# A change to a kernel

A Trainium2 kernel in raw Bass for eight cores. Each change is traced through the code before it is run; then its result is given, and at the end why.

## The inputs

From the reference program:

~~~python
kernel_name = 'mk_recurrent_d1_jaxref_1024_5ef590'
def setup_inputs(seed: int = 0):
    np.random.seed(seed)
    _w = jnp.asarray
    def _L0_attn_setup():
        import jax, jax.numpy as jnp
        import numpy as np
        B, L, D = (32, 2048, 1024)
        key = jax.random.key(seed)
        ks = jax.random.split(key, 6)
        x = jax.random.normal(ks[0], (B, L, D), dtype=jnp.float32)
        lam0 = jax.random.uniform(ks[1], (D,), minval=0.7, maxval=0.9, dtype=jnp.float32)
        lambda_log = jnp.log(lam0)
        gamma = jnp.ones((D,), dtype=jnp.float32)
        scale = 1.0 / np.sqrt(D)
        W_in = jax.random.normal(ks[2], (D, D), dtype=jnp.float32) * scale
        b_in = jnp.zeros((D,), dtype=jnp.float32)
        W_out = jax.random.normal(ks[3], (D, D), dtype=jnp.float32) * scale
        b_out = jnp.zeros((D,), dtype=jnp.float32)
        return {'x': x, 'lambda_log': lambda_log, 'gamma': gamma, 'W_in': W_in, 'b_in': b_in, 'W_out': W_out, 'b_out': b_out}
    _L0_attn_in = _L0_attn_setup()
    def _L0_ffn_setup():
        import jax, jax.numpy as jnp
        import numpy as np
        DIM = 1024
        HIDDEN = 3072
        SCALE = 1.0 / 127.0
        def _dequant(w_int, dtype):
            return w_int.astype(dtype) * jnp.asarray(SCALE, dtype)
        key = jax.random.key(seed)
        k_x, k_g, k_u, k_d = jax.random.split(key, 4)
        x = jax.random.normal(k_x, (4, 2048, DIM), dtype=jnp.float32)
        w_gate = jax.random.randint(k_g, (HIDDEN, DIM), -127, 128, dtype=jnp.int32)
        w_up = jax.random.randint(k_u, (HIDDEN, DIM), -127, 128, dtype=jnp.int32)
        w_down = jax.random.randint(k_d, (DIM, HIDDEN), -127, 128, dtype=jnp.int32)
        return {'x': x, 'w_gate': w_gate, 'w_up': w_up, 'w_down': w_down}
    _L0_ffn_in = _L0_ffn_setup()
    _d = {
        "L0_attn_x": _L0_attn_in["x"],
        "L0_attn_lambda_log": _L0_attn_in["lambda_log"],
        "L0_attn_gamma": _L0_attn_in["gamma"],
        "L0_attn_W_in": _L0_attn_in["W_in"],
        "L0_attn_b_in": _L0_attn_in["b_in"],
        "L0_attn_W_out": _L0_attn_in["W_out"],
        "L0_attn_b_out": _L0_attn_in["b_out"],
        "L0_ffn_w_gate": _L0_ffn_in["w_gate"],
        "L0_ffn_w_up": _L0_ffn_in["w_up"],
        "L0_ffn_w_down": _L0_ffn_in["w_down"],
    }
    _x0 = _d["L0_attn_x"]
    _d["L0_attn_x"] = jax.random.normal(jax.random.fold_in(jax.random.key(seed), 1), (2, 16384, 1024), dtype=_x0.dtype)
    del _x0
    return _d
~~~

## The kernel

This version passes the check below. Lines that stand in the diff are not repeated here, as marked.

~~~python
import contextlib
import numpy as np
import ml_dtypes
import concourse.bass as bass
import concourse.mybir as mybir
from concourse.bass_utils import run_bass_kernel_spmd
F32 = mybir.dt.float32
F16 = mybir.dt.float16
BF16 = mybir.dt.bfloat16
AF = mybir.ActivationFunctionType
ALU = mybir.AluOpType
D = 1024
H = 3072
T = 512
# ... lines 15 to 40 stand in the diff
    out_h = nc.dram_tensor("out", [NT * T, D], F32, kind="ExternalOutput").ap()
    ctx = contextlib.ExitStack()
# ... lines 43 to 61 stand in the diff
    sq6 = sb("sq6", [128, 6], F32)
    rstd6 = sb("rstd6", [128, 6], F32)
    negmr6 = sb("negmr6", [128, 6], F32)
    lam_sb = sb("lam_sb", [128, NK], F32)
    ll_sb = sb("ll_sb", [128, NK], F32)
    gam_sb = sb("gam_sb", [128, NK], F32)
    bin_sb = sb("bin_sb", [128, NK], F32)
    bgam_sb = sb("bgam_sb", [128, NK], F32)
    mask_sb = sb("mask_sb", [128, 1], F32)
    ident_sb = sb("ident_sb", [128, 128], F16)
    eps_sb = sb("eps_sb", [128, 1], F32)
    dummy_sb = sb("dummy_sb", [128, 1], F32)
    xw = xbuf[0]
    xnw = xbuf[0][:, 2 * D:3 * D].bitcast(F16)
    xnwT = s_sb[:, 0:NK * WARM].bitcast(F16)
    guw = s_sb[:, NK * WARM:2 * NK * WARM]
    pb = [ctx.enter_context(nc.psum_tensor(f"pb{i}", [128, 512], F32))
          for i in range(8)]
    pbh = [p[:, :].bitcast(F16) for p in pb]
    sem = lambda name: ctx.enter_context(nc.semaphore(name))
# ... lines 82 to 108 stand in the diff
    n_carry = lambda k: k + 1
    def width(k):
        return WARM if k == 0 else T
    def wait_x(eng, k):
        if k == 0:
            eng.wait_ge(s_xw, 16)
        elif k >= 2:
            eng.wait_ge(s_x[k % 2], 16 * (k // 2))
    def x_src(k):
        r0 = WARM + (k - 1) * T
        return xe[r0:r0 + T, :].rearrange("(j p) c -> p j c", p=128)
    def x_dst(k):
        return xbuf[k % 2][:, :].rearrange("p (j c) -> p j c", c=D)
    def tensor_prog(eng):
        def transpose_first():
            for j in range(4):
# ... lines 125 to 149 stand in the diff
                elif k == 1:
# ... lines 151 to 200 stand in the diff
                    eng.wait_ge(s_sev, n_s(k, b - 2))
                for kc in range(NK):
                    if b == 0:
                        eng.wait_ge(s_scan, n_u(k, kc))
                    ins = eng.matmul(
                        pb[b % 2][:, 0:512],
                        hTb[:, kc * T + m * 128:kc * T + m * 128 + 128],
                        woutT[:, kc * D + n * 512:kc * D + n * 512 + 512],
                        start=(kc == 0), stop=(kc == NK - 1))
                ins.then_inc(s_s, 1)
        def down(k, b):
            m, n = b // 2, b % 2
            if k >= 2:
                eng.wait_ge(s_dsilu, n_b(k - 1, b))
            if b < 2:
                eng.wait_ge(s_sev, n_s(k, 6 + b))
            for c in range(NHC):
# ... lines 218 to 242 stand in the diff
    def scalar_prog(eng):
        def sqrt(k, j, w):
            eng.wait_ge(s_aggr, n_stat(k, j))
            if k >= 2:
                eng.wait_ge(s_rstd, n_stat(k, j) - 1)
            a = 4 if k == 0 else j
            eng.activation(sq6[:, a:a + w], mv[:, 2 * a + 1:2 * (a + w):2], AF.Sqrt,
                           bias=eps_sb[:, 0:1]).then_inc(s_sqrt, 1)
        def ln_apply(k, j):
            eng.wait_ge(s_rstd, n_stat(k, j))
            if k == 1:
                eng.wait_ge(s_x1[j], 16)
            else:
                wait_x(eng, k)
            if k >= 2:
                eng.wait_ge(s_sev, n_s(k - 1, 2 * j + 1))
            a = 4 + j if k == 0 else j
            dst = xnw if k == 0 else xnb
            eng.activation(
                dst[:, j * D:(j + 1) * D], xbuf[k % 2][:, j * D:(j + 1) * D],
                AF.Identity, bias=negmr6[:, a:a + 1],
# ... lines 264 to 279 stand in the diff
            dst = guw if k == 0 else guT
# ... lines 281 to 316 stand in the diff
        eng.activation(dummy_sb[:, :], eps_sb[:, :], AF.Silu)
        tr_evict()
# ... lines 319 to 336 stand in the diff
                sqrt(k + 1, 0, 4)
                for j in range(4):
                    ln_apply(k + 1, j)
                    transpose(k + 1, j)
            eng.activation(dummy_sb[:, :], eps_sb[:, :], AF.Silu)
# ... lines 342 to 353 stand in the diff
            eng.drain()
            for i in range(w):
                ins = eng.bn_aggr(mv[:, 2 * (a + i):2 * (a + i) + 2],
                                  st[:, (j + i) * 12:(j + i + 1) * 12])
            ins.then_inc(s_aggr, 1)
        def rstd(k, j, w):
            a = 4 if k == 0 else j
            eng.wait_ge(s_sqrt, n_stat(k, j))
            eng.reciprocal(rstd6[:, a:a + w], sq6[:, a:a + w])
            eng.drain()
            eng.scalar_tensor_tensor(
                negmr6[:, a:a + w], mv[:, 2 * a:2 * (a + w):2], -1.0,
                rstd6[:, a:a + w], ALU.mult, ALU.mult).then_inc(s_rstd, 1)
# ... lines 367 to 373 stand in the diff
            eng.wait_ge(s_gu, n_u(k, ec))
            init = 0.0 if k == 0 else carry[:, ec:ec + 1]
            eng.tensor_tensor_scan(
                buf[:, ec * tw:(ec + 1) * tw],
                lam_sb[:, ec:ec + 1].broadcast_to([128, tw]),
                buf[:, ec * tw:(ec + 1) * tw],
                init, ALU.mult, ALU.add).then_inc(s_scan, 1)
        def save_carry(k):
            tw = width(k)
            buf = guw if k == 0 else guT[:, :]
            last = buf.rearrange("p (e t) -> p e t", t=tw)[:, :, tw - 1]
            eng.drain()
            if k == 0:
                eng.tensor_scalar_mul(carry[:, :], last, mask_sb[:, 0:1]).then_inc(s_carry, 1)
# ... lines 388 to 399 stand in the diff
            eng.wait_ge(s_r, n_r(k, m))
            eng.tensor_tensor(
                s_sb[:, m * D + n * 512:m * D + n * 512 + 512],
# ... lines 403 to 456 stand in the diff
                eng.drain()
                eng.tensor_add(xbuf[k % 2][:, blk], xbuf[k % 2][:, blk],
                               gslab[3][:, 256:512]).then_inc(s_comb_v, 1)
    def sync_prog(eng):
        for j in range(4):
# ... lines 462 to 473 stand in the diff
        eng.dma_start(out_h[rows, 0:512], xbuf[p][:, 3 * D:3 * D + 512]).then_inc(s_fin, 16)
        eng.wait_ge(s_comb, n_b(NT, 7))
        eng.wait_ge(s_comb_v, 1)
# ... lines 477 to 490 stand in the diff
            i = BORD.index(b)
            w = 256 if k == NT and b == 7 else 512
            blk = slice(m * D + n * 512, m * D + n * 512 + w)
            eng.wait_ge(s_dsilu, n_b(k, b))
            eng.tensor_mul(gslab[i % 4][:, 0:w], gslab[i % 4][:, 0:w], s_sb[:, blk])
            eng.drain()
            eng.tensor_add(xbuf[p][:, blk], xbuf[p][:, blk],
                           gslab[i % 4][:, 0:w]).then_inc(s_comb, 1)
            eng.drain()
        for j in range(4):
            eng.wait_ge(s_x1[j], 16)
# ... lines 502 to 527 stand in the diff
        eng.wait_ge(s_out[0], 64 * (NT // 2) - 16)
        eng.wait_ge(s_out[1], 64 * (NT // 2))
    with nc.Block() as block:
        @block.tensor
        def _(eng):
            tensor_prog(eng)
        @block.vector
        def _(eng):
            vector_prog(eng)
        @block.scalar
        def _(eng):
            scalar_prog(eng)
        @block.sync
        def _(eng):
            sync_prog(eng)
        @block.gpsimd
        def _(eng):
            gpsimd_prog(eng)
    ctx.close()
    return nc
def make_in_maps(inputs):
    x = np.ascontiguousarray(np.asarray(inputs["L0_attn_x"], dtype=np.float32))
    lam_log = np.asarray(inputs["L0_attn_lambda_log"], dtype=np.float32)
    gamma = np.asarray(inputs["L0_attn_gamma"], dtype=np.float32)
    w_in = np.asarray(inputs["L0_attn_W_in"], dtype=np.float32)
    b_in = np.asarray(inputs["L0_attn_b_in"], dtype=np.float32)
    w_out = np.asarray(inputs["L0_attn_W_out"], dtype=np.float32)
    b_out = np.asarray(inputs["L0_attn_b_out"], dtype=np.float32)
    wg = np.asarray(inputs["L0_ffn_w_gate"])
    wu = np.asarray(inputs["L0_ffn_w_up"])
    wd = np.asarray(inputs["L0_ffn_w_down"])
    def rows_of_partitions(w):
# ... lines 560 to 568 stand in the diff
        "wgu_t": np.ascontiguousarray(gu).astype(np.float16),
        "wd_t": rows_of_partitions(wd.T).astype(ml_dtypes.bfloat16),
        "ll": np.ascontiguousarray(lam_log.reshape(NK, 128).T),
        "gam": np.ascontiguousarray(gamma.reshape(NK, 128).T),
        "bin": np.ascontiguousarray(b_in.reshape(NK, 128).T),
        "bout": np.ascontiguousarray(b_out.reshape(1, D)),
        "ident": np.eye(128, dtype=np.float16),
        "epsv": np.full((128, 1), 1e-5, dtype=np.float32),
    }
    in_maps = []
    for core in range(8):
        b, q = core // 4, core % 4
        own = x[b, q * 4096:(q + 1) * 4096, :]
        if q > 0:
            warm = x[b, q * 4096 - WARM: q * 4096, :]
            mask = np.ones((128, 1), dtype=np.float32)
        else:
            warm = x[b, 0:WARM, :]
            mask = np.zeros((128, 1), dtype=np.float32)
        m = dict(shared)
        m["xe"] = np.ascontiguousarray(np.concatenate([warm, own], axis=0))
        m["mask"] = mask
        in_maps.append(m)
    return in_maps
def kernel(**inputs):
    nc = build_nc()
    in_maps = make_in_maps(inputs)
    res = run_bass_kernel_spmd(nc, in_maps, core_ids=list(range(8)))
    out = np.empty((2, 16384, D), dtype=np.float32)
    for core in range(8):
        b, q = core // 4, core % 4
        out[b, q * 4096:(q + 1) * 4096, :] = res.results[core]["out"]
    return out
~~~

## The check

Each version is built for the chip and then run in the instruction-level simulator with its race detector on. The run must end, and the outputs must be finite and agree with the reference within bounds. A version can fail by a data race, a semaphore race, a deadlock, NaN or inf, wrong values, a read of memory that it has not written, or a refusal by the build. The simulator fills memory that was never written with NaN and refuses most reads of bytes that still belong to an earlier tile.

## Change 1, to the kernel above

~~~diff
--- before.py
+++ after.py
@@ -15,26 +15,34 @@
 NT = 8
 NK = D // 128
 NHC = H // 128
-NGU = H // 256
+NG = H // 256
 WARM = 256
 QINV = 1.0 / 127.0
-NRING = 3
-NSETUP = 16 * 7
+NSETUP = 16 * 4
 BORD = (2, 3, 0, 1, 4, 5, 6, 7)
-C_WTR = 12
-C_WIN = 16
+G_WTR = 7
+G_WIN = 8
+A11, S2, S1, S3, A12, A22, S4 = range(7)
+A21 = S4
+SLOT = 2 * 4 * 128
+P1, P6, P5, P7, P2, P3, P4 = range(1, 8)
+G1, U1, G2, U2 = range(1, 5)
+D_U2, D_U4, D_C22, D_H11, D_C12, D_C21 = range(1, 7)
+A_P1, A_S11, A_S22, A_S12, A_S21 = range(1, 6)
+L_H22, L_H12, L_H21 = range(1, 4)
 def build_nc():
-    nc = bass.Bass("TRN2", target_bir_lowering=False)
+    nc = bass.Bass("TRN2", target_bir_lowering=False, dynamic_dma_scratch_size=2048)
     di = lambda name, sh, dt=F32: nc.dram_tensor(name, sh, dt, kind="ExternalInput").ap()
     xe = di("xe", [NT * T + WARM, D])
     win_t = di("win_t", [128, NK * D])
     wout_t = di("wout_t", [128, NK * D])
-    wgu_t = di("wgu_t", [NGU * 128, NK * 512], F16)
+    wgu_t = di("wgu_t", [NG * 128, 4 * SLOT], F16)
     wd_t = di("wd_t", [128, NHC * D], BF16)
     ll_h = di("ll", [128, NK])
     gam_h = di("gam", [128, NK])
     bin_h = di("bin", [128, NK])
     bout_h = di("bout", [1, D])
+    sums_h = nc.dram_tensor("sums", [NG * 128, 3 * SLOT], F16).ap()
     mask_h = di("mask", [128, 1])
     ident_h = di("ident", [128, 128], F16)
     eps_h = di("epsv", [128, 1])
@@ -43,19 +51,25 @@
     sb = lambda name, sh, dt: ctx.enter_context(nc.sbuf_tensor(name, sh, dt))
     winT = sb("winT", [128, NK * D], BF16)
     woutT = sb("woutT", [128, NK * D], BF16)
-    wgubuf = [sb(f"wgubuf{i}", [128, NK * 512], F16) for i in range(NRING)]
+    wbuf = [sb(f"wbuf{i}", [128, 7 * SLOT], F16) for i in range(2)]
     wdfull = sb("wdfull", [128, NHC * D], BF16)
     xbuf = [sb(f"xbuf{i}", [128, 4 * D], F32) for i in range(2)]
     xnb = sb("xnb", [128, 4 * D], F16)
     xnbT = sb("xnbT", [128, NK * T], F16)
+    tsum = sb("tsum", [128, 4 * 4 * 256], F16)
     guT = sb("guT", [128, NK * T], BF16)
     hTb = guT
     carry = sb("carry", [128, NK], F32)
     s_sb = sb("s_sb", [128, 4 * D], BF16)
     hbT = sb("hbT", [128, NHC * T], BF16)
-    siluT = [sb(f"siluT{i}", [128, T], BF16) for i in range(2)]
-    gslab = [sb(f"gslab{i}", [128, T], BF16) for i in range(4)]
-    boutb = sb("boutb", [128, D], F32)
+    silu = sb("silu", [128, 4 * 256], BF16)
+    pu = [sb(f"pu{i}", [128, 512], F32) for i in range(2)]
+    u4 = sb("u4", [128, 512], F32)
+    c22 = sb("c22", [128, 512], F32)
+    c12 = sb("c12", [128, 512], F32)
+    c21 = sb("c21", [128, 512], F32)
+    gslab = [c[:, :].bitcast(BF16)[:, i * 512:(i + 1) * 512] for c in (c22, c12) for i in range(2)]
+    boutb = sb("boutb", [128, D], BF16)
     stats = sb("stats", [128, 48], F32)
     statw = sb("statw", [128, 24], F32)
     mv = sb("mv", [128, 12], F32)
@@ -82,27 +96,42 @@
     s_x1 = [sem(f"s_x1_{j}") for j in range(4)]
     s_xw = sem("s_xw")
     s_x = [sem("s_x_even"), sem("s_x_odd")]
-    s_set, s_bout = sem("s_set"), sem("s_bout")
+    s_eps, s_id, s_set, s_bout = sem("s_eps"), sem("s_id"), sem("s_set"), sem("s_bout")
     s_win, s_wout = sem("s_win"), sem("s_wout")
     s_wd = [sem(f"s_wd{g}") for g in range(4)]
-    s_wgu = [sem(f"s_wgu{i}") for i in range(NRING)]
+    s_wa = [sem("s_wa_even"), sem("s_wa_odd")]
+    s_ws = [sem("s_ws_even"), sem("s_ws_odd")]
+    s_wb = [sem("s_wb_even"), sem("s_wb_odd")]
+    s_st = [sem("s_st_even"), sem("s_st_odd")]
+    s_p, s_d, s_a, s_l = sem("s_p"), sem("s_d"), sem("s_a"), sem("s_l")
+    s_sd, s_sp, s_s4, s_xt, s_t = sem("s_sd"), sem("s_sp"), sem("s_s4"), sem("s_xt"), sem("s_t")
     s_out = [sem("s_out_even"), sem("s_out_odd")]
     s_fin = sem("s_fin")
-    s_tr, s_u, s_gate, s_up = sem("s_tr"), sem("s_u"), sem("s_gate"), sem("s_up")
+    s_tr, s_u = sem("s_tr"), sem("s_u")
     s_s, s_down = sem("s_s"), sem("s_down")
     s_aggr, s_sqrt, s_rstd, s_ln = sem("s_aggr"), sem("s_sqrt"), sem("s_rstd"), sem("s_ln")
     s_lam, s_bgam, s_r = sem("s_lam"), sem("s_bgam"), sem("s_r")
-    s_xt = sem("s_xt")
     s_tev_a, s_tev_v = sem("s_tev_a"), sem("s_tev_v")
-    s_gu, s_gsilu, s_dsilu = sem("s_gu"), sem("s_gsilu"), sem("s_dsilu")
-    s_scan, s_carry, s_h, s_sev = sem("s_scan"), sem("s_carry"), sem("s_h"), sem("s_sev")
+    s_gu, s_dsilu = sem("s_gu"), sem("s_dsilu")
+    s_scan, s_carry, s_sev = sem("s_scan"), sem("s_carry"), sem("s_sev")
     s_comb, s_comb_v = sem("s_comb"), sem("s_comb_v")
     n_tr = lambda k, q: q + 1 if k == 1 else 5 + q
     n_tev = lambda k, i: i + 1 if k == 1 else 3
     n_ln = lambda k, j: j + 1 if k == 1 else 5 + j if k == 0 else 4 * k - 1 + j
     n_stat = lambda k, j: j + 1 if k == 1 else 5 if k == 0 else 4 + k
     n_u = lambda k, ec: 8 * k + ec + 1
-    n_c = lambda k, c: NHC * (k - 1) + c + 1
+    grp = lambda k, g: NG * (k - 1) + g
+    n_p = lambda G, i: 4 * G + i if G < NG else 4 * NG + 7 * (G - NG) + i
+    n_d = lambda G, i: 2 * G + i if G < NG else 2 * NG + 6 * (G - NG) + i
+    n_a = lambda G, i: 2 * G + i if G < NG else 2 * NG + 5 * (G - NG) + i
+    n_l = lambda G, i: 3 * (G - NG) + i
+    last_p = lambda G: n_p(G, U2 if G < NG else P4)
+    last_d = lambda G: n_d(G, 2 if G < NG else D_C21)
+    n_w = lambda G: 16 * (G // 2 + 1)
+    n_ws = lambda G: 16 * ((G - NG) // 2 + 1)
+    end = lambda k: grp(k, NG - 1)
+    def slot(G, i, n=1):
+        return wbuf[G % 2][:, i * SLOT:(i + n) * SLOT]
     n_s = lambda k, b: 8 * (k - 1) + b + 1
     n_r = lambda k, m: 4 * (k - 1) + m + 1
     n_b = lambda k, b: 8 * (k - 1) + BORD.index(b) + 1
@@ -125,25 +154,28 @@
                 eng.wait_ge(s_ln, n_ln(1, j))
                 for kc in range(NK):
                     ins = eng.transpose(
-                        pbh[kc // 2][:, (kc % 2) * T + j * 128:(kc % 2) * T + (j + 1) * 128],
+                        pbh[4 + kc // 2][:, (kc % 2) * T + j * 128:(kc % 2) * T + (j + 1) * 128],
                         xnb[:, j * D + kc * 128:j * D + (kc + 1) * 128],
                         ident_sb[:, :])
                     if j == 3 and kc % 2 == 1:
                         ins.then_inc(s_tr, 1)
         def transpose_warm():
             eng.wait_ge(s_ln, n_ln(0, 1))
+            eng.wait_ge(s_d, last_d(grp(1, G_WTR - 2)))
             for kc in range(NK):
                 for j in range(2):
                     ins = eng.transpose(
-                        pbh[kc // 4][:, (kc % 4) * WARM + j * 128:(kc % 4) * WARM + (j + 1) * 128],
+                        pbh[6 + kc // 4][:, (kc % 4) * WARM + j * 128:(kc % 4) * WARM + (j + 1) * 128],
                         xnw[:, j * D + kc * 128:j * D + (kc + 1) * 128],
                         ident_sb[:, :])
                 if kc % 4 == 3:
                     ins.then_inc(s_tr, 1)
         def project_in(k):
             tw = width(k)
+            b0 = 2 if k <= 1 else 4
             if k == 0:
                 eng.wait_ge(s_win, 16)
+                eng.wait_ge(s_d, last_d(grp(1, G_WIN - 2)))
             for ec in range(NK):
                 if ec >= 2:
                     eng.wait_ge(s_gu, n_u(k, ec - 2))
@@ -151,50 +183,88 @@
                     eng.wait_ge(s_gu, n_u(0, 6 + ec))
                 elif k >= 2:
                     eng.wait_ge(s_xt, 64 * (k - 1))
-                    eng.wait_ge(s_dsilu, n_b(k - 1, ec))
+                    eng.wait_ge(s_dsilu, n_b(k - 1, 4 + ec))
                 for kc in range(NK):
                     if ec == 0 and k == 0 and kc % 4 == 0:
                         eng.wait_ge(s_tev_v if kc else s_tev_a, n_tev(0, 0))
                     rhs = (xnwT[:, kc * WARM:(kc + 1) * WARM] if k == 0
                            else xnbT[:, kc * T:(kc + 1) * T])
                     ins = eng.matmul(
-                        pb[ec % 2][:, 0:tw],
+                        pb[b0 + ec % 2][:, 0:tw],
                         winT[:, kc * D + ec * 128:kc * D + ec * 128 + 128],
                         rhs, start=(kc == 0), stop=(kc == NK - 1))
                 ins.then_inc(s_u, 1)
-        def gate_up(k, c):
-            g, cc = c // 2, c % 2
-            G = (k - 1) * NGU + g
-            gb = 2 + 2 * cc
-            if cc == 0:
-                eng.wait_ge(s_wgu[G % NRING], 16 * (G // NRING + 1))
-            if c >= 2:
-                eng.wait_ge(s_gsilu, n_c(k, c - 2))
-            elif k >= 2:
-                eng.wait_ge(s_dsilu, n_b(k - 1, 3 if c == 0 else 5))
-            elif c == 0:
+        def plain_group(g):
+            G = grp(1, g)
+            bank = pb[4 * (G % 2):4 * (G % 2) + 4]
+            if g >= 2:
+                eng.wait_ge(s_d, last_d(G - 2))
+            elif g == 1:
                 eng.wait_ge(s_tev_a, n_tev(1, 1))
                 eng.wait_ge(s_tev_v, n_tev(1, 1))
-            for kc in range(NK):
-                ins = eng.matmul(
-                    pb[gb][:, 0:512],
-                    wgubuf[G % NRING][:, kc * 512 + cc * 128:kc * 512 + cc * 128 + 128],
-                    xnbT[:, kc * T:(kc + 1) * T],
-                    start=(kc == 0), stop=(kc == NK - 1))
-            ins.then_inc(s_gate, 1)
-            if c >= 2:
-                eng.wait_ge(s_h, n_c(k, c - 2))
-            for kc in range(NK):
-                ins = eng.matmul(
-                    pb[gb + 1][:, 0:512],
-                    wgubuf[G % NRING][:, kc * 512 + 256 + cc * 128:kc * 512 + 256 + cc * 128 + 128],
-                    xnbT[:, kc * T:(kc + 1) * T],
-                    start=(kc == 0), stop=(kc == NK - 1))
-            ins.then_inc(s_up, 1)
+            if g == G_WTR:
+                eng.wait_ge(s_tev_a, n_tev(0, 0))
+                eng.wait_ge(s_tev_v, n_tev(0, 0))
+            eng.wait_ge(s_wa[G % 2], n_w(G))
+            eng.wait_ge(s_wb[G % 2], n_w(G))
+            for i, (lo, hi, half) in enumerate(((A11, A12, 0), (A11, A12, 1),
+                                                (A21, A22, 0), (A21, A22, 1))):
+                if g == G_WIN and i == 2:
+                    eng.wait_ge(s_gu, n_u(1, 7))
+                for kc in range(NK):
+                    if g == 0 and i == 0 and kc % 2 == 0:
+                        eng.wait_ge(s_tev_v if kc % 4 else s_tev_a, n_tev(1, kc // 4))
+                    w = slot(G, hi if kc >= 4 else lo)
+                    col = half * 512 + (kc % 4) * 128
+                    ins = eng.matmul(
+                        bank[i][:, :], w[:, col:col + 128],
+                        xnbT[:, kc * T:(kc + 1) * T],
+                        start=(kc == 0), stop=(kc == NK - 1))
+                ins.then_inc(s_p, 1)
+        def group(k, g):
+            G = grp(k, g)
+            q = G % 2
+            pa, pp6, pp5, pp7 = pb[4 * q:4 * q + 4]
+            b11 = lambda kc: xnbT[:, kc * T:kc * T + 256]
+            b21 = lambda kc: xnbT[:, (4 + kc) * T:(4 + kc) * T + 256]
+            b22 = lambda kc: xnbT[:, (4 + kc) * T + 256:(5 + kc) * T]
+            tt = lambda i: lambda kc: tsum[:, (i * 4 + kc) * 256:(i * 4 + kc + 1) * 256]
+            def product(bank, piece, rhs, first):
+                w = slot(G, piece)
+                for half in range(2):
+                    for kc in range(4):
+                        ins = eng.matmul(
+                            bank[:, half * 256:half * 256 + 256],
+                            w[:, half * 512 + kc * 128:half * 512 + kc * 128 + 128],
+                            rhs(kc), start=(first and half == 0 and kc == 0),
+                            stop=(half == 1 and kc == 3), skip_group_check=True)
+                ins.then_inc(s_p, 1)
+            if g >= 2:
+                eng.wait_ge(s_d, last_d(G - 2))
+            elif g == 0:
+                eng.wait_ge(s_dsilu, n_b(k - 1, 1))
+                eng.wait_ge(s_t, k - 1)
+            else:
+                eng.wait_ge(s_dsilu, n_b(k - 1, 7))
+                eng.wait_ge(s_gu, n_u(k, 7))
+            eng.wait_ge(s_wa[q], n_w(G))
+            product(pa, A11, b11, True)
+            eng.wait_ge(s_ws[q], n_ws(G))
+            product(pp6, S2, tt(1), True)
+            product(pp5, S1, tt(0), True)
+            product(pp7, S3, tt(2), True)
+            eng.wait_ge(s_wb[q], n_w(G))
+            eng.wait_ge(s_a, n_a(G, A_P1))
+            product(pa, A12, b21, False)
+            eng.wait_ge(s_s4, G - NG + 1)
+            eng.wait_ge(s_d, n_d(G, D_U4))
+            product(pp5, S4, b22, False)
+            eng.wait_ge(s_d, n_d(G, D_C22))
+            product(pp7, A22, tt(3), False)
         def project_out(k):
             if k == 1:
                 eng.wait_ge(s_wout, 16)
-            eng.wait_ge(s_gu, n_u(k, 7))
+            eng.wait_ge(s_d, last_d(end(k) - 1))
             for b in range(8):
                 m, n = b // 2, b % 2
                 if b >= 2:
@@ -218,25 +288,30 @@
                 if k == 1 and c % 6 == 0 and b == BORD[0]:
                     eng.wait_ge(s_wd[c // 6], 16)
                 if b == BORD[0] and c == 0:
-                    eng.wait_ge(s_h, n_c(k, NHC - 1))
+                    eng.wait_ge(s_d, last_d(end(k)))
+                    if k >= 2:
+                        eng.wait_ge(s_l, n_l(end(k), L_H21))
                 ins = eng.matmul(
                     pb[b][:, 0:512],
                     hbT[:, c * T + m * 128:c * T + m * 128 + 128],
                     wdfull[:, c * D + n * 512:c * D + n * 512 + 512],
                     start=(c == 0), stop=(c == NHC - 1))
             ins.then_inc(s_down, 1)
-        eng.wait_ge(s_set, NSETUP)
+        eng.wait_ge(s_id, 16)
         transpose_first()
         for k in range(1, NT + 1):
             if k >= 2:
                 project_in(k)
-            for c in range(NHC):
-                if k == 1 and c == C_WTR:
+            for g in range(NG):
+                if k >= 2:
+                    group(k, g)
+                    continue
+                if g == G_WTR:
                     transpose_warm()
-                if k == 1 and c == C_WIN:
+                if g == G_WIN:
                     project_in(0)
                     project_in(1)
-                gate_up(k, c)
+                plain_group(g)
             project_out(k)
             for b in BORD:
                 down(k, b)
@@ -264,16 +339,17 @@
                 scale=rstd6[:, a:a + 1]).then_inc(s_ln, 1)
         def transpose(k, j):
             eng.wait_ge(s_ln, n_ln(k, j))
-            eng.wait_ge(s_up, n_c(k - 1, NHC - 1))
+            eng.wait_ge(s_p, last_p(end(k - 1)))
             eng.dma_start_transpose(
                 xnbT[:, :].rearrange("p (k t) -> p k t", t=T)[:, :, j * 128:(j + 1) * 128],
                 xnb[:, j * D:(j + 1) * D]).then_inc(s_xt, 16)
         def tr_evict():
             for q in (0, 2):
                 eng.wait_ge(s_tr, n_tr(1, q))
-                eng.copy(xnbT[:, q * D:(q + 1) * D], pbh[q][:, :]).then_inc(s_tev_a, 1)
+                eng.copy(xnbT[:, q * D:(q + 1) * D], pbh[q + 4][:, :]).then_inc(s_tev_a, 1)
         def gu(k):
             tw = width(k)
+            b0 = 2 if k <= 1 else 4
             if k >= 2:
                 eng.wait_ge(s_carry, n_carry(k - 1))
                 eng.wait_ge(s_s, n_s(k - 1, 7))
@@ -281,36 +357,63 @@
             for ec in range(NK):
                 eng.wait_ge(s_u, n_u(k, ec))
                 eng.activation(
-                    dst[:, ec * tw:(ec + 1) * tw], pb[ec % 2][:, 0:tw],
+                    dst[:, ec * tw:(ec + 1) * tw], pb[b0 + ec % 2][:, 0:tw],
                     AF.Identity, bias=bgam_sb[:, ec:ec + 1],
                     scale=gam_sb[:, ec:ec + 1]).then_inc(s_gu, 1)
-        def gate_silu(k, c):
-            eng.wait_ge(s_gate, n_c(k, c))
-            if c >= 2:
-                eng.wait_ge(s_h, n_c(k, c - 2))
-            eng.activation(
-                siluT[c % 2][:, :], pb[2 + 2 * (c % 2)][:, 0:512],
-                AF.Silu, scale=QINV).then_inc(s_gsilu, 1)
+        def plain_group(g):
+            G = grp(1, g)
+            for i in range(2):
+                eng.wait_ge(s_p, n_p(G, G2 if i else G1))
+                if g >= 1:
+                    eng.wait_ge(s_d, n_d(G - 1, i + 1))
+                eng.activation(silu[:, i * 512:(i + 1) * 512], pb[4 * (G % 2) + 2 * i][:, :],
+                               AF.Silu, scale=QINV).then_inc(s_a, 1)
+        def group(k, g):
+            G = grp(k, g)
+            pa = pb[4 * (G % 2)]
+            def gate(col, src):
+                eng.activation(silu[:, col:col + 256], src[:, 0:256],
+                               AF.Silu, scale=QINV).then_inc(s_a, 1)
+            eng.wait_ge(s_p, n_p(G, P1))
+            if G >= NG + 2:
+                eng.wait_ge(s_d, n_d(G - 2, D_C21))
+            eng.copy(pu[G % 2][:, :], pa[:, :]).then_inc(s_a, 1)
+            eng.wait_ge(s_p, n_p(G, P2))
+            eng.wait_ge(s_d, last_d(G - 1))
+            gate(0, pa)
+            eng.wait_ge(s_d, n_d(G, D_C22))
+            if G > NG:
+                eng.wait_ge(s_l, n_l(G - 1, L_H22))
+            gate(768, c22)
+            eng.wait_ge(s_d, n_d(G, D_C12))
+            if G > NG:
+                eng.wait_ge(s_l, n_l(G - 1, L_H12))
+            gate(256, c12)
+            eng.wait_ge(s_d, n_d(G, D_C21))
+            if G > NG:
+                eng.wait_ge(s_l, n_l(G - 1, L_H21))
+            gate(512, c21)
         def down_silu(k, b):
             i = BORD.index(b)
             eng.wait_ge(s_down, n_b(k, b))
-            if k >= 2 or i >= 4:
+            if i >= 4:
                 eng.wait_ge(s_comb, n_b(k, b) - 4)
+            elif k >= 2:
+                eng.wait_ge(s_l, n_l(end(k), L_H21))
             if k == NT and b == 7:
                 for h in range(2):
                     eng.activation(gslab[i % 4][:, h * 256:(h + 1) * 256],
                                    pb[b][:, h * 256:(h + 1) * 256], AF.Silu,
-                                   scale=QINV).then_inc(s_dsilu, 1)
+                                   scale=QINV * QINV).then_inc(s_dsilu, 1)
                 return
             eng.activation(gslab[i % 4][:, :], pb[b][:, 0:512], AF.Silu,
-                           scale=QINV).then_inc(s_dsilu, 1)
-        for src, dst in ((eps_h, eps_sb), (ident_h, ident_sb), (ll_h, ll_sb),
-                         (gam_h, gam_sb), (bin_h, bin_sb), (mask_h, mask_sb),
-                         ):
+                           scale=QINV * QINV).then_inc(s_dsilu, 1)
+        eng.dma_start(eps_sb[:, :], eps_h[:, :]).then_inc(s_eps, 16)
+        eng.dma_start(ident_sb[:, :], ident_h[:, :]).then_inc(s_id, 16)
+        for src, dst in ((ll_h, ll_sb), (gam_h, gam_sb), (bin_h, bin_sb), (mask_h, mask_sb)):
             eng.dma_start(dst[:, :], src[:, :]).then_inc(s_set, 16)
-        eng.dma_start(boutb[:, :], bout_h[0:1, :].to_broadcast([128, D])).then_inc(s_set, 16)
-        eng.wait_ge(s_set, NSETUP)
-        eng.activation(lam_sb[:, :], ll_sb[:, :], AF.Exp).then_inc(s_lam, 1)
+        eng.wait_ge(s_eps, 16)
+        eng.activation(dummy_sb[:, :], eps_sb[:, :], AF.Sqrt)
         for j in range(4):
             sqrt(1, j, 1)
             ln_apply(1, j)
@@ -319,18 +422,24 @@
         for k in range(1, NT + 1):
             if k >= 2:
                 gu(k)
-            for c in range(NHC):
-                if k == 1 and c == C_WTR:
+            for g in range(NG):
+                if k >= 2:
+                    group(k, g)
+                    continue
+                if g == G_WTR:
                     eng.wait_ge(s_tr, n_tr(0, 0))
-                    eng.copy(xnwT[:, 0:D], pbh[0][:, :]).then_inc(s_tev_a, 1)
-                if k == 1 and c == C_WIN:
+                    eng.copy(xnwT[:, 0:D], pbh[6][:, :]).then_inc(s_tev_a, 1)
+                if g == G_WIN:
                     eng.wait_ge(s_bgam, 1)
                     gu(0)
                     gu(1)
-                gate_silu(k, c)
-                if k == 1 and c == 6:
+                plain_group(g)
+                if g == 3:
                     sqrt(0, 0, 2)
-                if k == 1 and c == 8:
+                    eng.wait_ge(s_set, NSETUP)
+                    eng.activation(lam_sb[:, :], ll_sb[:, :], AF.Exp).then_inc(s_lam, 1)
+                    eng.activation(dummy_sb[:, :], eps_sb[:, :], AF.Silu)
+                if g == 4:
                     ln_apply(0, 0)
                     ln_apply(0, 1)
             if k < NT:
@@ -342,12 +451,12 @@
             for b in BORD:
                 down_silu(k, b)
     def vector_prog(eng):
+        def bn_half(k, i):
+            st = statw if k == 0 else stats
+            eng.bn_stats(st[:, i * 6:i * 6 + 6], xbuf[k % 2][:, i * 512:i * 512 + 512])
         def bn(k, j):
-            st = statw if k == 0 else stats
-            for h in range(2):
-                eng.bn_stats(
-                    st[:, j * 12 + 6 * h:j * 12 + 6 * h + 6],
-                    xbuf[k % 2][:, j * D + 512 * h:j * D + 512 * h + 512])
+            bn_half(k, 2 * j)
+            bn_half(k, 2 * j + 1)
         def aggr(k, j, w):
             st = statw if k == 0 else stats
             a = 4 if k == 0 else j
@@ -367,7 +476,7 @@
         def tr_evict():
             for q in (1, 3):
                 eng.wait_ge(s_tr, n_tr(1, q))
-                eng.tensor_copy(xnbT[:, q * D:(q + 1) * D], pbh[q][:, :]).then_inc(s_tev_v, 1)
+                eng.tensor_copy(xnbT[:, q * D:(q + 1) * D], pbh[q + 4][:, :]).then_inc(s_tev_v, 1)
         def scan(k, ec):
             tw = width(k)
             buf = guw if k == 0 else guT
@@ -388,12 +497,64 @@
             else:
                 eng.tensor_copy(carry[:, :], last).then_inc(s_carry, 1)
             eng.drain()
-        def hidden(k, c):
-            eng.wait_ge(s_up, n_c(k, c))
-            eng.wait_ge(s_gsilu, n_c(k, c))
-            eng.scalar_tensor_tensor(
-                hbT[:, c * T:(c + 1) * T], pb[3 + 2 * (c % 2)][:, 0:512],
-                QINV, siluT[c % 2][:, :], ALU.mult, ALU.mult).then_inc(s_h, 1)
+        def weight_sums(g):
+            G = grp(1, g)
+            if g >= 2:
+                eng.wait_ge(s_st[G % 2], 16 * (g // 2))
+            eng.wait_ge(s_wa[G % 2], n_w(G))
+            eng.wait_ge(s_wb[G % 2], n_w(G))
+            eng.tensor_add(slot(G, S1), slot(G, A21), slot(G, A22))
+            eng.drain()
+            eng.tensor_sub(slot(G, S2), slot(G, S1), slot(G, A11)).then_inc(s_sd, 1)
+        def token_sums(k):
+            x4 = xnbT[:, :].rearrange("p (d k h t) -> p d k h t", d=2, h=2, t=256)
+            t4 = tsum[:, :].rearrange("p (i k t) -> p i k t", i=4, t=256)
+            eng.wait_ge(s_xt, 64 * (k - 1))
+            eng.wait_ge(s_p, last_p(end(k - 1)))
+            eng.tensor_sub(t4[:, 0], x4[:, 0, :, 1], x4[:, 0, :, 0])
+            eng.tensor_sub(t4[:, 2], x4[:, 1, :, 1], x4[:, 0, :, 1])
+            eng.drain()
+            eng.tensor_sub(t4[:, 1], x4[:, 1, :, 1], t4[:, 0])
+            eng.drain()
+            eng.tensor_sub(t4[:, 3], x4[:, 1, :, 0], t4[:, 1]).then_inc(s_t, 1)
+        def plain_group(g):
+            G = grp(1, g)
+            for i in range(2):
+                c = 2 * g + i
+                eng.wait_ge(s_p, n_p(G, U2 if i else U1))
+                eng.wait_ge(s_a, n_a(G, i + 1))
+                eng.tensor_mul(hbT[:, c * T:(c + 1) * T], pb[4 * (G % 2) + 2 * i + 1][:, :],
+                               silu[:, i * 512:(i + 1) * 512]).then_inc(s_d, 1)
+        def group(k, g):
+            G = grp(k, g)
+            pa, pp6, pp5, pp7 = pb[4 * (G % 2):4 * (G % 2) + 4]
+            u2 = pu[G % 2]
+            h1 = 2 * g * T
+            eng.wait_ge(s_a, n_a(G, A_P1))
+            eng.wait_ge(s_p, n_p(G, P6))
+            eng.tensor_add(u2[:, :], pp6[:, :], u2[:, :]).then_inc(s_d, 1)
+            eng.drain()
+            eng.wait_ge(s_p, n_p(G, P5))
+            eng.tensor_add(u4[:, :], pp5[:, :], u2[:, :]).then_inc(s_d, 1)
+            eng.drain()
+            eng.wait_ge(s_p, n_p(G, P7))
+            if g == 0:
+                eng.wait_ge(s_comb, n_b(k - 1, 7))
+            else:
+                eng.wait_ge(s_l, n_l(G - 1, L_H22))
+            eng.tensor_add(c22[:, :], pp7[:, :], u4[:, :]).then_inc(s_d, 1)
+            eng.wait_ge(s_a, n_a(G, A_S11))
+            if g == 0:
+                eng.wait_ge(s_down, n_b(k - 1, 7))
+            eng.tensor_mul(hbT[:, h1:h1 + 256], pa[:, 256:512], silu[:, 0:256]).then_inc(s_d, 1)
+            eng.wait_ge(s_p, n_p(G, P3))
+            if g >= 1:
+                eng.wait_ge(s_l, n_l(G - 1, L_H12))
+            eng.tensor_add(c12[:, :], pp5[:, :], u2[:, :]).then_inc(s_d, 1)
+            eng.wait_ge(s_p, n_p(G, P4))
+            if g >= 1:
+                eng.wait_ge(s_l, n_l(G - 1, L_H21))
+            eng.tensor_add(c21[:, :], pp7[:, :], u2[:, :]).then_inc(s_d, 1)
         def s_evict(k, b):
             m, n = b // 2, b % 2
             eng.wait_ge(s_s, n_s(k, b))
@@ -403,54 +564,61 @@
                 pb[b % 2][:, 0:512],
                 xnb[:, m * D + n * 512:m * D + n * 512 + 512],
                 ALU.add).then_inc(s_sev, 1)
-        eng.wait_ge(s_set, NSETUP)
-        eng.tensor_mul(bgam_sb[:, :], bin_sb[:, :], gam_sb[:, :]).then_inc(s_bgam, 1)
         for j in range(4):
             eng.wait_ge(s_x1[j], 16)
             bn(1, j)
             aggr(1, j, 1)
-            rstd(1, j, 1)
+            if j:
+                rstd(1, j - 1, 1)
+        rstd(1, 3, 1)
         tr_evict()
         for k in range(1, NT + 1):
-            for c in range(NHC):
-                if k == 1 and c == C_WTR:
+            if k >= 2:
+                for ec in range(NK):
+                    scan(k, ec)
+                save_carry(k)
+            for g in range(NG):
+                if k >= 2:
+                    group(k, g)
+                    continue
+                if g == G_WTR:
                     eng.wait_ge(s_tr, n_tr(0, 1))
-                    eng.tensor_copy(xnwT[:, D:2 * D], pbh[1][:, :]).then_inc(s_tev_v, 1)
-                if k == 1 and c == C_WIN:
+                    eng.tensor_copy(xnwT[:, D:2 * D], pbh[7][:, :]).then_inc(s_tev_v, 1)
+                if g == G_WIN:
                     eng.wait_ge(s_lam, 1)
                     for ec in range(NK):
                         scan(0, ec)
                     save_carry(0)
-                if k >= 2 and c == 0:
-                    eng.wait_ge(s_down, n_b(k - 1, 7))
-                hidden(k, c)
-                if k == 1 and c == 5:
+                weight_sums(g)
+                plain_group(g)
+                if g == 2:
                     wait_x(eng, 0)
                     bn(0, 0)
                     bn(0, 1)
                     aggr(0, 0, 2)
-                if k == 1 and c == 7:
+                if g == 3:
                     rstd(0, 0, 2)
-                if k == 1 and c >= C_WIN:
-                    scan(1, c - C_WIN)
-                elif k >= 2 and c % 3 == 1:
-                    scan(k, c // 3)
-                if k < NT and 17 <= c < 21:
-                    if c == 17:
-                        wait_x(eng, k + 1)
-                    bn(k + 1, c - 17)
-                if k < NT and c == 22:
-                    aggr(k + 1, 0, 4)
-            save_carry(k)
-            if k >= 2:
+                    eng.wait_ge(s_set, NSETUP)
+                    eng.tensor_mul(bgam_sb[:, :], bin_sb[:, :], gam_sb[:, :]).then_inc(s_bgam, 1)
+                if g >= G_WIN:
+                    scan(1, 2 * (g - G_WIN))
+                    scan(1, 2 * (g - G_WIN) + 1)
+            if k == 1:
+                save_carry(1)
+                eng.wait_ge(s_u, n_u(0, 7))
+            else:
                 eng.wait_ge(s_comb, n_b(k - 1, 7))
+            if k < NT:
+                wait_x(eng, k + 1)
+            for b in range(8):
+                s_evict(k, b)
+                if k < NT:
+                    bn_half(k + 1, b)
+            if k < NT:
+                aggr(k + 1, 0, 4)
+                rstd(k + 1, 0, 4)
+                token_sums(k + 1)
             else:
-                eng.wait_ge(s_u, n_u(0, 7))
-            for b in range(8):
-                if b == 2 and k < NT:
-                    rstd(k + 1, 0, 4)
-                s_evict(k, b)
-            if k == NT:
                 eng.wait_ge(s_dsilu, n_b(k, 7) + 1)
                 blk = slice(3 * D + 768, 3 * D + 1024)
                 eng.tensor_mul(gslab[3][:, 256:512], gslab[3][:, 256:512], s_sb[:, blk])
@@ -462,12 +630,33 @@
             r0 = WARM + j * 128
             eng.dma_start(xbuf[1][:, j * D:(j + 1) * D],
                           xe[r0:r0 + 128, :]).then_inc(s_x1[j], 16)
-        for G in range(NT * NGU):
-            if G >= NRING:
-                eng.wait_ge(s_up, 2 * (G - NRING) + 2)
-            g = G % NGU
-            eng.dma_start(wgubuf[G % NRING][:, :],
-                          wgu_t[g * 128:(g + 1) * 128, :]).then_inc(s_wgu[G % NRING], 16)
+        for G in range(NT * NG):
+            g, q = G % NG, G % 2
+            rows = slice(g * 128, (g + 1) * 128)
+            if G >= 2:
+                eng.wait_ge(s_p, n_p(G - 2, U1 if G - 2 < NG else P1))
+            eng.dma_start(slot(G, A11), wgu_t[rows, 0:SLOT]).then_inc(s_wa[q], 16)
+            if G >= NG:
+                eng.wait_ge(s_st[q], 16 * (NG // 2))
+                if G - 2 >= NG:
+                    eng.wait_ge(s_p, n_p(G - 2, P7))
+                    eng.wait_ge(s_s4, G - 2 - NG + 1)
+                eng.dma_start(slot(G, S2, 3), sums_h[rows, :]).then_inc(s_ws[q], 16)
+            if G >= 2:
+                eng.wait_ge(s_p, last_p(G - 2))
+            if G < NG:
+                if G >= 2:
+                    eng.wait_ge(s_sd, G - 1)
+                    eng.wait_ge(s_sp, G - 1)
+                eng.dma_start(slot(G, A12, 3), wgu_t[rows, SLOT:4 * SLOT]).then_inc(s_wb[q], 16)
+            else:
+                eng.dma_start(slot(G, A12, 2), wgu_t[rows, SLOT:3 * SLOT]).then_inc(s_wb[q], 16)
+            if 1 <= G <= NG:
+                g1 = G - 1
+                eng.wait_ge(s_sd, g1 + 1)
+                eng.wait_ge(s_sp, g1 + 1)
+                eng.dma_start(sums_h[g1 * 128:(g1 + 1) * 128, :],
+                              slot(g1, S2, 3)).then_inc(s_st[g1 % 2], 16)
         p = NT % 2
         rows = slice((NT - 1) * T + 384, NT * T)
         eng.wait_ge(s_comb, n_b(NT, 6))
@@ -477,14 +666,40 @@
         eng.dma_start(out_h[rows, 512:1024], xbuf[p][:, 3 * D + 512:4 * D]).then_inc(s_fin, 16)
         eng.wait_ge(s_fin, 32)
     def gpsimd_prog(eng):
-        def residual(k):
-            for m in range(4):
-                if m == 0 and k == 1:
-                    eng.wait_ge(s_tr, n_tr(1, 3))
-                elif m == 0:
-                    eng.wait_ge(s_xt, 64 * (k - 1))
-                blk = slice(m * D, (m + 1) * D)
-                eng.tensor_add(xnb[:, blk], xnb[:, blk], boutb[:, :]).then_inc(s_r, 1)
+        def residual(k, m):
+            if k == 1:
+                eng.wait_ge(s_tr, n_tr(1, 3))
+            else:
+                eng.wait_ge(s_xt, 64 * (k - 1))
+            blk = slice(m * D, (m + 1) * D)
+            eng.tensor_add(xnb[:, blk], xnb[:, blk], boutb[:, :]).then_inc(s_r, 1)
+        def weight_diff(g):
+            G = grp(1, g)
+            if g >= 2:
+                eng.wait_ge(s_st[G % 2], 16 * (g // 2))
+            eng.wait_ge(s_wa[G % 2], n_w(G))
+            eng.wait_ge(s_wb[G % 2], n_w(G))
+            eng.tensor_sub(slot(G, S3), slot(G, A11), slot(G, A21)).then_inc(s_sp, 1)
+        def fourth_sum(G):
+            eng.wait_ge(s_ws[G % 2], n_ws(G))
+            eng.wait_ge(s_wb[G % 2], n_w(G))
+            eng.tensor_sub(slot(G, S4), slot(G, A12), slot(G, S2)).then_inc(s_s4, 1)
+        def hidden(k, g):
+            G = grp(k, g)
+            h1, h2 = 2 * g * T, (2 * g + 1) * T
+            eng.wait_ge(s_a, n_a(G, A_S22))
+            if g == 0:
+                eng.wait_ge(s_down, n_b(k - 1, 7))
+            eng.tensor_mul(hbT[:, h2 + 256:h2 + 512], c22[:, 256:512],
+                           silu[:, 768:1024]).then_inc(s_l, 1)
+            if g + 1 < NG:
+                fourth_sum(G + 1)
+            eng.wait_ge(s_a, n_a(G, A_S12))
+            eng.tensor_mul(hbT[:, h1 + 256:h1 + 512], c12[:, 256:512],
+                           silu[:, 256:512]).then_inc(s_l, 1)
+            eng.wait_ge(s_a, n_a(G, A_S21))
+            eng.tensor_mul(hbT[:, h2:h2 + 256], c21[:, 256:512],
+                           silu[:, 512:768]).then_inc(s_l, 1)
         def combine(k, b):
             p = k % 2
             m, n = b // 2, b % 2
@@ -502,26 +717,37 @@
         eng.dma_start(xw[:, 0:2 * D].rearrange("p (j c) -> p j c", c=D),
                       xe[0:WARM, :].rearrange("(j p) c -> p j c", p=128)).then_inc(s_xw, 16)
         eng.dma_start(winT[:, :], win_t[:, :]).then_inc(s_win, 16)
-        eng.wait_ge(s_set, NSETUP)
-        residual(1)
-        eng.wait_ge(s_tr, n_tr(0, 1))
-        eng.dma_start(x_dst(2), x_src(2)).then_inc(s_x[0], 16)
-        eng.dma_start(woutT[:, :], wout_t[:, :]).then_inc(s_wout, 16)
-        for g in range(4):
-            eng.wait_ge(s_up, n_c(1, C_WIN + g))
-            eng.dma_start(wdfull[:, g * 6 * D:(g + 1) * 6 * D],
-                          wd_t[:, g * 6 * D:(g + 1) * 6 * D]).then_inc(s_wd[g], 16)
+        eng.dma_start(boutb[:, :], bout_h[0:1, :].to_broadcast([128, D])).then_inc(s_bout, 16)
+        weight_diff(0)
+        eng.wait_ge(s_bout, 16)
+        for g in range(1, NG):
+            weight_diff(g)
+            if g <= 4:
+                residual(1, g - 1)
+            if g == G_WTR:
+                eng.wait_ge(s_tr, n_tr(0, 1))
+                eng.dma_start(x_dst(2), x_src(2)).then_inc(s_x[0], 16)
+                eng.dma_start(woutT[:, :], wout_t[:, :]).then_inc(s_wout, 16)
+            if g >= G_WIN:
+                i = g - G_WIN
+                eng.dma_start(wdfull[:, i * 6 * D:(i + 1) * 6 * D],
+                              wd_t[:, i * 6 * D:(i + 1) * 6 * D]).then_inc(s_wd[i], 16)
         for k in range(1, NT + 1):
             p = k % 2
             if k >= 2:
-                residual(k)
-            for b in BORD:
+                for g in range(NG):
+                    hidden(k, g)
+            for i, b in enumerate(BORD):
                 m, n = b // 2, b % 2
                 combine(k, b)
                 if n == 1 and not (k == NT and m == 3):
                     eng.dma_start(
                         out_h[(k - 1) * T + m * 128:(k - 1) * T + m * 128 + 128, :],
                         xbuf[p][:, m * D:(m + 1) * D]).then_inc(s_out[p], 16)
+                if k < NT and 3 <= i < 7:
+                    residual(k + 1, i - 3)
+            if k < NT:
+                fourth_sum(grp(k + 1, 0))
             if k + 2 <= NT:
                 eng.wait_ge(s_out[p], 64 * ((k + 1) // 2))
                 eng.dma_start(x_dst(k + 2), x_src(k + 2)).then_inc(s_x[p], 16)
@@ -560,9 +786,10 @@
         n = w.shape[0] // 128
         return np.ascontiguousarray(
             w.reshape(n, 128, w.shape[1]).transpose(1, 0, 2).reshape(128, -1))
-    gu = np.concatenate([wg.T.reshape(NK, 128, NGU, 256),
-                         wu.T.reshape(NK, 128, NGU, 256)], axis=3)
-    gu = gu.transpose(2, 1, 0, 3).reshape(NGU * 128, NK * 512)
+    gu = np.stack([wg, wu]).reshape(2, NG, 2, 128, 2, 4, 128)
+    gu = gu.transpose(1, 6, 2, 4, 0, 5, 3)
+    gu = np.stack([gu[:, :, 0, 0], gu[:, :, 0, 1], gu[:, :, 1, 1], gu[:, :, 1, 0]], axis=2)
+    gu = gu.reshape(NG * 128, 4 * SLOT)
     shared = {
         "win_t": rows_of_partitions(w_in.T),
         "wout_t": rows_of_partitions(w_out.T),
~~~

### Trace

1. The diff, in order.
- Constants, slot indices, `sums_h`, `dynamic_dma_scratch_size=2048`.
- SBUF: `wbuf`, `tsum`, `silu`, `pu`, `u4`, `c22`, `c12`, `c21`; `gslab` becomes views of `c22`/`c12`; `boutb` becomes bf16.
- Semaphores and counters: `s_wa/ws/wb/st/p/d/a/l/sd/sp/s4/t`.
- PE: first transposes to banks 4-7, warm ones to 6-7, `plain_group` for k=1, a seven-product `group` for k>=2, `project_in` in banks 2,3 or 4,5.
- ACT: split setup, `plain_group`, `group`, `down_silu` scaled by QINV².
- DVE: `weight_sums`, `token_sums`, groups, scans moved first, `bn_half` between evictions.
- SP: weight loads, sum stores and reloads.
- Pool: `weight_diff`, `fourth_sum`, `hidden`, `residual` split.
- Host: `gu` reordered.

2. Does SBUF fit? In bytes per partition: `winT`+`woutT` 32768, `wbuf` 28672, `wdfull` 49152, `xbuf` 32768, five 8192 tiles (`xnb`, `xnbT`, `tsum`, `guT`, `s_sb`) 40960, `hbT` 24576, `silu` 2048, `pu` 4096, `u4` 2048, three c tiles 6144, `boutb` 2048. That is 225280. Small tiles come to about 1000 with 32-byte rounding, so about 226270. The Trainium skill's SBUF page gives 224 KiB active with the descriptor scratch taken out; 229376-2048=227328. About 1 KiB remains, so it fits by this sum.

3. Is the algebra right? S1=A21+A22, S2=S1-A11, S3=A11-A21, S4=A12-S2. `x4` index is (d,k,h,t), kc=4d+k. T1=B12-B11, T3=B22-B12, T2=B22-T1, slot 3=B21-T2. U2=P1+P6, U4=U2+P5, C22=P7+U4, C12=(P5+P3)+U2, C21=(P7+A22·(B21-T2))+U2, C11=P1+P2. All four are the Winograd identities. Integer weight sums reach at most 508, exact in fp16. The host transpose gives g,p,row,K-half,gate/up,kc,m; the stack A11,A12,A22,A21 matches slots 0 and 4,5,6. The up factor is unscaled in both group forms, and QINV² in `down_silu` restores it.

4. PSUM bits: P1 has `start` only at half 0, kc 0. Half 1 finds cleared bits and overwrites. `product(pa, A12, b21, False)` then adds on set bits. Both halves are written before the second product, so nothing stale is added.

5. Can PE add to a bank while another engine reads it? `pa` waits `n_a(G, A_P1)`, after ACT's copy. `pp5` waits `D_U4`, `pp7` waits `D_C22`. ACT's gate reads `pa` after P2, and DVE's `tensor_mul` follows `A_S11`. Reuse two groups later waits `last_d(G - 2)`, which follows them. For k=2, g=0 (G=12, banks 0-3): `n_b(k - 1, 1)` covers BORD's first four, 2,3,0,1. g=1 waits bank 7's silu and `n_u(k, 7)`, clearing `project_in`'s 4,5. Each pair is ordered.

6. k=1 banks. Group 0 uses 0-3 while transposes sit in 4-7; group 1 waits all evictions. Group 0's kc waits: 0→a,1; 2→v,1; 4→a,2; 6→v,2, matching q=0,1,2,3. Warm transposes in 6,7 wait group 5; group 7 waits counts 3 and 3. `project_in(0)` in 2,3 waits group 6; group 8's third product waits `n_u(1, 7)`. `project_out` in 0,1 waits group 10 or its later equivalent. No bank overlaps.

7. Counter values. ACT increments P1,S11,S22,S12,S21: five, as `n_a`. DVE: U2,U4,C22,H11,C12,C21: six. PE: P1,P6,P5,P7,P2,P3,P4: seven. Pool: H22,H12,H21: three. First G=12: n_p(12,1)=49 after 48 plain increments; n_d(12,1)=25 after 24. The middle and last groups use the same linear formulas.

8. Weight ring: can a load overwrite a slot in use? Trip 2's A11 load waits U1 of group 0, and trip 1 had waited `s_sd`≥1 and `s_sp`≥1, so DVE and Pool reads of A11 are over. A12..A21 wait `last_p(0)` and both sums. S slots: `weight_sums(2)` waits `s_st[0]`≥16, the store of group 0. Trip 12 reloads sums after `s_st[0]`≥96: six even stores, the last issued on trip 11. Trip 13 needs the odd six, the last issued on trip 12. Trip 14 waits P7 of G=12 and `s_s4`≥1. Slot 6 for S4 at G=14 is written only after `s_wb` of 14, itself behind `last_p(12)`. At G=12, S4 replaces A21 of group 10, whose PE readers ended before `s_wb` and whose sums ended before the stores. The ring holds.

9. Semaphore sharing: each same-parity load is issued after PE consumed the previous one, and Pool's reads gate through `s_sp` or `s_s4`. Stores of one parity are chained through `s_st`. `s_set` is waited only at its full 64, now excluding eps and ident. The DMA page's warning about two transfers filling one count is therefore met.

10. Aliased `gslab`. `down_silu` i<4, k>=2 waits `L_H21` of the last group, which follows every c22/c12 reader (ACT gates through `A_S21`, Pool in turn). DVE's first C22 of the next k waits `n_b(k - 1, 7)` on `s_comb`; C12 follows on the same queue. `silu` rewrites wait `last_d(G-1)`, H22, H12 and H21 respectively. `pu` waits C21 of G-2. `u4` and `u2` chains have drains.

11. `xnbT`/`tsum`: transposes wait `last_p(end(k-1))`. That includes every tsum product, and PE's `s_t` wait puts token sums before it. `token_sums` waits all four transposes and `last_p`. `residual(k+1)` alters `xnb` only after `s_xt` is full. `s_sb` evictions wait the previous combine.

12. Deadlock? Pool runs `fourth_sum(G+1)` between H22(G) and H12(G); it needs trip G+1's loads, behind `last_p(G-1)`. PE's G-1 needs H22(G-2) through C22 and its own `s_s4`, both earlier on Pool. Near a k boundary DVE evicts, aggregates and then waits `s_sqrt`; ACT has finished its groups and issues sqrt, ln, transposes before `down_silu`, all without needing down. For k>=2 DVE's `wait_x(k+1)` needs Pool's load at the end of k-1. At k=1, the lagged `rstd(1, j-1)` follows `aggr(j)`, while ACT's sqrt j needs only aggr j. No cycle.

13. Operand legality: each DVE add takes one PSUM input; Pool reads only SBUF; the casting `boutb` DMA moved to the Pool queue, as the skill's DMA page requires for casts. The builder's handling of `skip_group_check` is not printed.

14. Forecast: no fault found. The riskiest accesses are the S4 write over A21, closed by `s_wb` after `last_p(G - 2)`, and the narrow SBUF total, which adds up. Passing is expected, with residual risk from the small DMA scratch.

Verdict before the run: it passes the check (chance of passing: 83 in 100).

### Result

The version passed the check. It also gave the right result on a Trainium2 chip.

## Why change 1 passed

A near version failed with a data race:

~~~text
RaceCondition: Single-core race (core 0)
WRITE(wbuf0) without proper synchronization with prior op READ(wbuf0) which is Pool instruction #54, but this WRITE is only synchronized with Pool instructions through #38. The current op is SDMA packets on HWDGE queue of SP (qSPDynamicHW) engines 0,1,2,3,4,5,6,7,8,9,10,11,12,13,14,15 (#47 on engine 0).
Prior Instruction I-13874 :  PL TensorTensor out=[dt.float16@wbuf0_set+6144:[[7168, 128], [1, 1024]]] in=[dt.float16@wbuf0_set+4096:[[7168, 128], [1, 1024]], dt.float16@wbuf0_set+1024:[[7168, 128], [1, 1024]]] op=AluOpType.subtract  update:S[s_s4]++1
[cut]
~~~

From that version to this one:

~~~diff
--- before.py
+++ after.py
@@ -641,4 +641,5 @@
                 if G - 2 >= NG:
                     eng.wait_ge(s_p, n_p(G - 2, P7))
+                    eng.wait_ge(s_s4, G - 2 - NG + 1)
                 eng.dma_start(slot(G, S2, 3), sums_h[rows, :]).then_inc(s_ws[q], 16)
             if G >= 2:
~~~

The tight place is the reload of the three sum slots. `fourth_sum` on Pool computes `slot(G, A12)` minus `slot(G, S2)` into `slot(G, S4)`. Two trips later SP overwrites that S2 with `eng.dma_start(slot(G, S2, 3), sums_h[rows, :])`.

`eng.wait_ge(s_p, n_p(G - 2, P7))` proves only that PE has finished with S2, S1 and S3. PE issues P1, P6, P5 and P7 before it waits on `s_s4`, so P7 says nothing about Pool's read. `eng.wait_ge(s_s4, G - 2 - NG + 1)` closes that: for G=14 it asks for 1, the first increment, attached to the subtraction of G=12. The A12 read needs no such line, because the A12 load waits for `last_p(G - 2)`, and PE's P3 waits on `s_s4`.

The near version lacks that one line. Its message names the prior read, I-13874: a subtract with output at 6144 and inputs at 4096 and 1024. With SLOT = 1024 these are S4, A12 and S2. The write is an SDMA write on SP's queue. Its slot is not printed, but after that subtraction SP overwrites only two of the slots it touches, S2 and A12, and the A12 load is ordered through `last_p(G - 2)`, so the write is the sums reload. The rule comes from the code and the message: a DMA needs waits or an explicit drain that put it after every engine's read of the bytes it overwrites, directly or through another engine's wait.

The trace in hindsight. Step 8 decided it: "Trip 14 waits P7 of G=12 and `s_s4`≥1" names the protecting wait, and step 9 says Pool's reads gate through `s_s4`. Neither says that P7 alone leaves Pool's S2 read open, and step 14 ranked the S4 write over A21 above it.

Step 13 is false in "each DVE add takes one PSUM input": the `tensor_add` in `weight_sums` takes none; the count is at most one. Step 12's "ACT's sqrt j needs only aggr j" holds for its own wait but leaves out queue order: for j of 1 or more it stands behind `ln_apply(1, j - 1)`, which waits for `rstd(1, j - 1)`. That adds no cycle.

The byte total of 225280, the 508 bound, and 49, 25 and 96 recount correctly. The pass settles the open doubts about SBUF space, `skip_group_check` and the small DMA scratch for this version.

To carry over. When a change lets a second engine read a ring slot that a DMA refills, check that the refill waits on that engine's own count, or on a count that follows a wait for it (an explicit drain serves where that engine itself issues the refill); a matmul count taken before PE waits on that engine, directly or through another engine's wait, does not cover its read.
